# A change to a kernel

A Trainium2 kernel in raw Bass for eight cores. Each change is traced through the code before it is run; then its result is given, and at the end why.

## The inputs

From the reference program:

~~~python
kernel_name = 'mk_seq_postln_d1_jaxref_1024_7f197d'
~~~

The reference program's inputs, by name, type and shape, before any split over the cores:

~~~text
L0_attn_x: float32 [8, 2048, 1024]
L0_attn_W_qkv: float32 [3072, 1024]
L0_attn_b_qkv: float32 [3072]
L0_attn_W_gate: float32 [1024, 1024]
L0_attn_b_gate: float32 [1024]
L0_ffn_wqkv: float32 [2, 1024, 1536]
L0_ffn_q_scale: float32 [2, 64]
L0_ffn_k_scale: float32 [2, 64]
L0_ffn_wo: float32 [2, 512, 1024]
L0_ffn_ln_g: float32 [2, 1024]
L0_ffn_ln_b: float32 [2, 1024]
L0_ffn_w1: float32 [2, 1024, 5460]
L0_ffn_b1: float32 [2, 5460]
L0_ffn_w2: float32 [2, 2730, 1024]
L0_ffn_b2: float32 [2, 1024]
~~~

## The kernel

This version passes the check below. Parts that the changes do not touch are left out, as marked.

~~~python
import numpy as np
import ml_dtypes
from contextlib import ExitStack
import concourse.bass as bass
import concourse.mybir as mybir
from concourse.alu_op_type import AluOpType as OP
from concourse.bass_utils import run_bass_kernel_spmd
F32 = mybir.dt.float32
BF16 = mybir.dt.bfloat16
FP16 = mybir.dt.float16
AX = mybir.AxisListType
AF = mybir.ActivationFunctionType
BB = ml_dtypes.bfloat16
T, D, DJ = 2048, 1024, 8
NB, BT = 4, 512
XW = 16 + BT
HEADS, DH, INNER = 8, 64, 512
WIN = 512
HID = 2730
NPC = 22
TAIL = HID - 21 * 128
QK_SCALE = 8.0
NSTEP = 8
NSLOT = 5
NLOAD = 19
C_K, C_V, C_G, C_Q = 0, 8, 16, 24
C_L, C_LW = 32, 70
O_B1A, O_B1G, O_B2, O_LG, O_LB, O_KS, O_QS = 0, 22, 44, 52, 60, 68, 69
N_VEC = C_L + 2 * C_LW
SEM_NAMES = (
    "vec_in", "const_in", "x_in0", "x_in0b", "wa_kv0", "wa_q0", "x_in1", "x_in2", "x_in3", "wqkv_in", "wo_in", "tab_in",
    "slot_in0", "slot_in1", "slot_in2", "slot_in3", "slot_in4", "prep",
    "filled",
    "k_sb", "kv", "cum", "carry", "t1", "g_lin", "g_exp", "g_ln", "gate", "gated", "s_sum",
    "l_sq", "l_sum", "l_hi", "l_lo", "l_m2", "l_var", "l_ln", "l_rs", "l_mr", "l_mul", "l_ap", "h_mul", "h_ap", "hn", "halo",
    "x1_st0", "x1_st1", "x1_st2", "x1_st3",
    "z_sq", "ss_ln", "rn", "zn", "rot_a", "rot_b", "roped", "v_sb",
    "s_min", "p_exp", "den", "p_norm", "pt_a", "pt_b", "o_sb", "x2",
    "gelu", "hg", "x3",
    "x1_ld", "y_add", "out_st0", "out_st1", "out_st2", "out_st3",
) + tuple(f"wa_in{m}" for m in range(8))
def weave(main, side, lo=0.0, hi=1.0):
    out, n, k = [], len(main), 0
    for i, p in enumerate(main):
        out.append(p)
        f = ((i + 1) / n - lo) / (hi - lo)
        upto = len(side) if i == n - 1 else max(0, min(len(side), int(round(f * len(side)))))
        out += side[k:upto]
        k = max(k, upto)
    return out
def a0_pieces(b, m0=0, m1=DJ, split=False):
    return [(k, b, m, x) for m in range(m0, m1) for x in "GKVQ"
            for k in (("a0h", "a0") if split else ("a0",))]
def ln_stats(kind, i):
    out = [("lq", kind, i, 0)]
    for j in range(DJ):
        if j + 1 < DJ:
            out.append(("lq", kind, i, j + 1))
        out.append(("lst", kind, i, j))
    return out + [("lch", kind, i)]
def summed(kind, i):
    return kind == "F" and i > 0
def ln_sums(i):
    out = [("lq", "F", i, 0)]
    for j in range(1, DJ):
        out += [("lq", "F", i, j), ("lsum", "F", i, j)]
    return out + [("lhl", "F", i), ("lst", "F", i, 0), ("lst", "F", i, 1)]
def qkv_pieces(n):
    out = []
    for c in range(DJ + 3):
        if 2 <= c < DJ + 2:
            out.append(("zn", n, c - 2))
        if c < DJ:
            out.append(("qk", n, c))
        if c >= 3:
            out.append(("zs", n, c - 3))
        if 1 <= c <= DJ:
            out.append(("ss", n, c - 1))
        if c % 2 == 1 and c < DJ:
            out.append(("v", n, c // 2))
        if c >= 3:
            out.append(("ro", n, c - 3))
    return out
def a0_steps(b, m, x):
    if x == "G":
        return [("ag", b, m, s) for s in range(4)]
    return {"K": [("ak", b, m)], "V": [("dk", b, m, 0), ("dk", b, m, 1)], "Q": [("dq", b, m)]}[x]
def with_steps(pieces):
    out = []
    for p in pieces:
        out.append(p)
        if p[0] == "a0":
            out += a0_steps(*p[1:])
    return out
class FirstSteps:
    def __init__(self):
        self.wait = {"act": [], "dve": []}
        self.held, self.before = [], None
# ... lines 99 to 111 left out
    def needs(self, s):
        k, b, m = s[:3]
        g, last = (b, m), (b, m - 1)
        if k == "ag":
            return [("ag", *g, s[3] - 1)] if 0 < s[3] < 3 else \
                [("ag", *g, 2), ("dq", *last)] if s[3] else [("ag", *last, 3)]
        if k == "ak":
            return [("dk", *last, 0)]
        if k == "dk":
            return [("dk", *g, 0), ("dq", *last)] if s[3] else [("ak", *g), ("dk", *last, 1)]
        return [("dk", *g, 1), ("ag", *last, 3)]
    def give(self, out, s):
        q = self.wait["act" if s[0] in ("ag", "ak") else "dve"]
        if s not in q:
            return
        for d in self.needs(s):
            self.give(out, d)
        q.remove(s)
        if s in self.held:
            self.held.remove(s)
        out.append(s)
    def some(self, out, eng, upto):
        for s in self.wait[eng][:upto]:
            self.give(out, s)
def attn_pieces(n, fill=(), norm=(), then=()):
    out, k, kn = [], 0, 0
    first = FirstSteps()
    def spread(u, share):
        nonlocal k
        at = u + share if u < 16 else 16 + 1.6 * share if u == 16 else 17.6 + 0.4 * share
        upto = int(len(fill) * at / 18 + 1e-6)
        for p in fill[k:upto]:
            first.product(out, p)
        k = max(k, upto)
    for u in range(16 + 2):
# ... lines 147 to 149 left out
            out.append(("sc", n, u))
        spread(u, 0.57)
        first.some(out, "act", 2)
        if 1 <= u <= 16:
            out.append(("tp", n, u - 1, 0))
        if u == 17:
            spread(u, 1.0)
            out.extend(then)
        if u >= 2:
            out.append(("av", n, u - 2))
            if (u - 2) % 4 == 3:
                out.append(("ot", n, (u - 2) // 4))
        first.some(out, "dve", 3)
        upto = len(norm) * min(u, 16) // 16
        out.extend(norm[kn:upto])
        kn = upto
        spread(u, 1.0)
        if 1 <= u <= 16:
            out.append(("tp", n, u - 1, 1))
        first.some(out, "act", 2)
    first.some(out, "act", 99)
    first.some(out, "dve", 99)
    return out
def w1_pieces(n):
    return [("w1", n, c, x) for c in range(NPC - 1) for x in "ga"] + [("w1", n, NPC - 1, "t")]
def w2_pieces(n):
    return [("w2", n, dc, pc) for dc in range(DJ) for pc in range(NPC)]
# ... lines 177 to 179 left out
    w1 = [w1_pieces(n) for n in range(NSTEP)]
    wo = [[("wo", n, m) for m in range(DJ)] for n in range(NSTEP)]
# ... lines 182 to 192 left out
    o += with_steps(weave(q, weave(a0_pieces(3, 0, 2), lap[2], 0.0, 0.4))) + ln_stats("F", 0)
# ... lines 194 to 231 left out
class Prog:
    def __init__(self, nc):
        self.nc = nc
        self.st = ExitStack()
        self.order = build_order()
        self._number()
        self._declare_dram()
        self._alloc()
        self.S = {n: self.st.enter_context(nc.semaphore(n)) for n in SEM_NAMES}
    def _number(self):
        self.F, self.RB, self.SQ, self.LF = {}, {}, {}, {}
        self.LQ, self.LAP, self.HC, self.NAP = {}, {}, {}, {}
        self.AI = {}
        filled = sq = lq = ap = halo = hap = 0
# ... lines 246 to 248 left out
        for p in self.order:
# ... lines 250 to 253 left out
            if k in ("a0h", "v", "wo", "w1", "tp") or (k == "w2" and p[3] == 0) \
                    or (k == "a0" and p[1:] not in self.RB):
                if k == "tp":
                    r = 2
                elif k == "w1" or (k == "wo" and p[1]) or not attn:
                    r = banks[0]
                else:
                    r = next(x for x in banks if x != 2 and x not in opened)
                banks.remove(r)
                banks.append(r)
                if k in ("a0h", "w2"):
                    opened.add(r)
                self.RB[p[:3] if k == "w2" else p[1:] if k in ("a0", "a0h") else p] = r
            if k in ("a0", "lst", "qk", "ss", "zs", "v", "sc", "tp", "av", "wo", "w1") \
                    or (k == "w2" and p[3] == NPC - 1):
                filled += 1
                self.F[p] = filled
            if k == "a0" or (k == "w2" and p[3] == NPC - 1):
                opened.discard(self.RB[p[1:] if k == "a0" else p[:3]])
            if k in ("lq", "qk"):
                self.SQ[p] = sq % 4
                sq += 1
            if k == "lch":
                self.LQ[p[1:]] = lq
                self.LF[p[1:]] = len([1 for x in self.LF if summed(*x)])
                self.LAP[p[1:]] = ap
# ... lines 280 to 300 left out
    def _declare_dram(self):
        nc = self.nc
        def inp(name, shape, dt=F32):
            return nc.dram_tensor(name, shape, dt, kind="ExternalInput").ap()
        self.dx = inp("xT", [NB, 128, DJ * BT])
        self.dwa = inp("wa", [8, 128, 4096])
        self.dwqkv = inp("wqkv_i", [2, 128, 12288])
        self.dwo = inp("wo_i", [2, 128, 4096])
        self.dw1 = inp("w1_i", [2, 11, 128, 4096])
        self.dw2 = inp("w2_i", [2, DJ, 128, NPC * 128])
        self.dvec = inp("vecs", [128, N_VEC])
        self.dtab = inp("rope", [NB, 128, 4 * BT], FP16)
        self.dmask = inp("mask", [128, 256], BF16)
        self.deye = inp("eye", [128, 128], BF16)
        self.dones = inp("onem", [128, 128], BF16)
        self.dbd = inp("bd", [128, 128], BF16)
        self.dsw = inp("sw", [128, 128], FP16)
        self.dout = nc.dram_tensor("outT", [D, T], F32, kind="ExternalOutput").ap()
        self.dx1 = nc.dram_tensor("x1h", [NB, 128, DJ * BT], BF16, kind="Internal").ap()
    def sb(self, name, cols, dtype=BF16):
        return self.st.enter_context(self.nc.sbuf_tensor(name, [128, cols], dtype))
    def _alloc(self):
        self.XT = self.sb("XT", DJ * NB * XW)
        self.WA = self.sb("WA", 8 * 4096)
        self.WQKV = self.sb("WQKV", 12288)
        self.WO = self.sb("WO", 4096)
        self.KT = self.sb("KT", 4 * 2 * BT, FP16)
        self.V = self.sb("V", 8 * BT)
        self.QT = self.sb("QT", 4 * BT, FP16)
        self.OT = self.QT[:].bitcast(BF16)
        self.TAB = self.sb("TAB", 4 * BT, FP16)
        self.SQB = self.sb("SQB", 4 * BT)
        self.RN = self.sb("RN", 2 * BT, F32)
        self.ZN = self.sb("ZN", 2 * BT, FP16)
        self.RA = self.sb("RA", 2 * BT, FP16)
        self.RBT = self.sb("RBT", BT, FP16)
        self.P = self.sb("P", 2 * 1280)
        self.PT = self.sb("PT", 2 * 1280)
        f = self.P[:].bitcast(F32)
        self.SUMS = [f[:, BT * k:BT * (k + 1)] for k in range(2)]
        self.HILO = [[self.PT[:, BT * (2 * s + k):BT * (2 * s + k + 1)] for k in range(2)]
                     for s in range(2)]
        self.MASK = self.sb("MASK", 256)
        self.NM = self.sb("NM", 4, F32)
        self.DEN = self.sb("DEN", 4, F32)
        self.RC = self.sb("RC", 2, F32)
        self.V1 = self.sb("V1", BT, F32)
        self.R = self.sb("R", BT, F32)
# ... lines 349 to 356 left out
        f = self.X1[:].bitcast(F32)
        self.KV, self.CS, self.E = f[:, 0:512], f[:, 512:1024], f[:, 1024:1536]
        self.T1, self.T2 = self.X1[:, 3072:3584], self.X1[:, 3584:4096]
        self.KB, self.GS = self.GT[:, 0:512], self.GT[:, 512:1024]
        self.VEC = self.sb("VEC", N_VEC, F32)
        self.GB = self.sb("GB", 8, F32)
        self.QS = self.sb("QS", 2, F32)
        self.CAR = self.sb("CAR", 8, F32)
        self.CST = self.sb("CST", 4, F32)
        self.ONEM = self.sb("ONEM", 128)
        self.BD = self.sb("BD", 128)
        self.EYE = self.sb("EYE", 128)
        self.SW = self.sb("SW", 128, FP16)
        ps = self.st.enter_context(self.nc.psum_tensor("pR", [128, 3 * 512], F32))
        self.pS = self.st.enter_context(self.nc.psum_tensor("pS", [128, 2048], F32))
        self.pO = self.st.enter_context(self.nc.psum_tensor("pO", [128, 512], F32))
        self.ring = [ps[:, 512 * k:512 * (k + 1)] for k in range(3)]
        self.pT = ps[:, 1024:1536].bitcast(BF16)
        self.XTv = self.XT[:].rearrange("p (j b n) -> p j b n", j=DJ, b=NB)
    def x(self, j, b, shift=0):
        o = (j * NB + b) * XW + 16 - shift
        return self.XT[:, o:o + BT]
    def xs(self, j, b):
        return self.x(j, b, 1 if j >= 4 else 0)
    def xj(self, j0, j1, b, shift=0):
        return self.XTv[:, j0:j1, b, 16 - shift:XW - shift]
    def zbuf(self, t, c):
        return t[:, BT * (c % 2):BT * (c % 2 + 1)]
    def slot(self, i):
        return self.WA[:, 4096 * (i % NSLOT):4096 * (i % NSLOT + 1)]
    def hg(self, c):
        o = 4096 * NSLOT + 512 * c
        return self.WA[:, o:o + 512]
    def sbank(self, k):
        return self.pS[:, 512 * k:512 * (k + 1)]
    def vec(self, l, o):
        c = C_L + C_LW * l + o
        return self.VEC[:, c:c + 1]
    def kt(self, g, slot, lo, hi):
        o = (g * 2 + slot) * BT
        return self.KT[:, o + lo:o + hi]
    def asum(self, b):
        return self.HN if b == 1 else self.SB
    def lsrc(self, kind, i, j):
        if kind == "A":
            return self.asum(i)[:, BT * j:BT * (j + 1)]
        if kind == "F":
            return self.xs(j, i % NB)
        return self.x(j, i)
    @staticmethod
    def window(n, t):
        return (4 - t if n % NB else 0), t + 1
    def pe(self, e):
        S, F = self.S, self.F
        free = [None, None, None]
        halved = None
        n_sc = n_zn = n_ss = n_ro = n_ln = n_ot = 0
        for p in self.order:
            k = p[0]
            if p in self.RB:
                r = self.RB[p]
                if free[r]:
                    e.wait_ge(S[free[r][0]], free[r][1])
                bank = self.ring[r]
            if k in ("a0", "a0h"):
                _, b, m, x = p
                i = self.AI[b, m]
                r = self.RB[p[1:]]
                bank = self.ring[r]
# ... lines 426 to 438 left out
                        e.wait_ge(S["x_in0b"], 16)
                    ins = e.matmul(bank, self.WA[:, w0 + 128 * j:w0 + 128 * (j + 1)], self.x(j, b),
                                   start=(j == 0), stop=(j == DJ - 1))
                if k == "a0h":
                    halved = p[1:]
                else:
                    ins.then_inc(S["filled"], 1)
                    free[r] = ({"K": "k_sb", "V": "kv", "G": "g_lin", "Q": "t1"}[x], i + 1)
            elif k == "lst":
                _, kind, i, j = p
                q = self.LQ[kind, i]
                if j == 0:
                    e.wait_ge(S["const_in"], 80)
                    if n_sc:
                        e.wait_ge(S["p_exp"], 2 * n_sc)
                    if n_zn:
                        e.wait_ge(S["zn"], n_zn)
                        e.wait_ge(S["ss_ln"], n_ss)
                    if q:
                        e.wait_ge(S["l_mr"], q)
                n_ln = q + 1
                if summed(kind, i):
                    e.wait_ge(S["l_lo"] if j else S["l_hi"], 2 * self.LF[kind, i] + 2)
                    for s in range(2):
                        ins = e.matmul(self.sbank(2 + s), self.ONEM[:], self.HILO[s][j],
# ... lines 464 to 472 left out
            elif k == "qk":
                _, n, c = p
                l, b = n // NB, n % NB
                if c == 0:
# ... lines 477 to 487 left out
                    if n_sc:
                        e.wait_ge(S["p_exp"], 2 * n_sc)
                if c == 2 and n_ln:
                    e.wait_ge(S["l_mr"], n_ln)
                if c >= 3:
                    e.wait_ge(S["zn"], 8 * n + c - 2)
                elif n:
                    e.wait_ge(S["zn"], 8 * n)
                for j in range(DJ):
                    o = 1024 * c + 128 * j
# ... lines 498 to 500 left out
            elif k == "ss":
                _, n, c = p
                e.wait_ge(S["z_sq"], 8 * n + c + 1)
                if c == 0:
                    if n_ln:
                        e.wait_ge(S["l_mr"], n_ln)
                if n_ss:
                    e.wait_ge(S["ss_ln"], n_ss)
                q = self.SQ["qk", n, c]
                e.matmul(self.sbank(3), self.BD[:], self.SQB[:, BT * q:BT * (q + 1)],
                         start=True, stop=True).then_inc(S["filled"], 1)
                n_ss += 1
            elif k == "ro":
                n_ro += 1
            elif k == "zs":
                _, n, c = p
                e.wait_ge(S["zn"], 8 * n + c + 1)
                if n_ro:
                    e.wait_ge(S["rot_b"], n_ro)
                if c == 0 and n_ot:
                    e.wait_ge(S["o_sb"], n_ot)
                e.matmul(self.pO[:], self.SW[:], self.zbuf(self.ZN, c),
                         start=True, stop=True).then_inc(S["filled"], 1)
                n_zn += 1
            elif k == "v":
                _, n, t = p
                b = n % NB
                for j in range(DJ):
                    ins = e.matmul(bank, self.xs(j, b)[:, 128 * t:128 * (t + 1)],
                                   self.WQKV[:, 8192 + 512 * j:8192 + 512 * (j + 1)],
                                   start=(j == 0), stop=(j == DJ - 1))
                ins.then_inc(S["filled"], 1)
                free[r] = ("v_sb", 4 * n + t + 1)
            elif k == "sc":
                _, n, u = p
# ... lines 536 to 545 left out
                for hd in range(2):
                    if u == 0:
                        e.wait_ge(S["zn"], 8 * n + 8)
                        if hd:
                            e.wait_ge(S["ss_ln"], 8 * n + 8)
                    if hd and n_ln:
                        e.wait_ge(S["l_mr"], n_ln)
                    if n_sc:
                        e.wait_ge(S["p_exp"], 2 * n_sc - 1 + hd)
                    for m0, o in edges:
                        e.matmul(self.pS[:, 1024 * hd + o:1024 * hd + o + 128], self.EYE[:],
                                 self.MASK[:, m0:m0 + 128], start=True, stop=False)
                if t == 0:
                    e.wait_ge(S["roped"], 8 * n + 2 * g + 2)
                for i, (kslot, lo, hi, o) in enumerate(parts):
                    ends = i == len(parts) - 1 or parts[i + 1][3] // 512 > o // 512
# ... lines 562 to 568 left out
            elif k == "tp":
                _, n, u, hd = p
                U = 16 * n + u
# ... lines 572 to 576 left out
                                      self.EYE[:])
                ins.then_inc(S["filled"], 1)
                free[2] = ("pt_b" if hd else "pt_a", U + 1)
            elif k == "av":
                _, n, u = p
                g, t = u // 4, u % 4
                U = 16 * n + u
                if u < 4:
                    e.wait_ge(S["v_sb"], 4 * n + t + 1)
                if t == 0:
                    if n_ot:
                        e.wait_ge(S["o_sb"], n_ot)
                    e.wait_ge(S["rot_b"], n_ro)
                e.wait_ge(S["pt_a"], U + 1)
                e.wait_ge(S["pt_b"], U + 1)
                before, own = self.window(n, t)
                nch = before + own
                for kc in range(nch):
                    vt = 4 * (1 - n % 2) + t + kc if kc < before else 4 * (n % 2) + kc - before
                    for hd in range(2):
                        o = 1280 * (U % 2) + 128 * (nch * hd + kc)
                        ins = e.matmul(self.pO[64 * hd:64 * hd + 64, 128 * t:128 * (t + 1)],
                                       self.V[:, BT * vt + 64 * (2 * g + hd):
                                              BT * vt + 64 * (2 * g + hd + 1)],
                                       self.PT[:, o:o + 128], start=(kc == 0), stop=(kc == nch - 1))
# ... lines 602 to 604 left out
            elif k == "wo":
                _, n, m = p
                if m == 0:
                    e.wait_ge(S["o_sb"], 4 * n + 4)
                    e.wait_ge(S["wo_in"], 16 * (n // NB + 1))
                for g in range(4):
# ... lines 611 to 646 left out
    def act(self, e):
        S, F = self.S, self.F
# ... lines 649 to 651 left out
        for p in self.order:
            k = p[0]
            if k == "ak":
                _, b, m = p
                i = self.AI[b, m]
                e.wait_ge(S["filled"], F["a0", b, m, "K"])
                if i:
                    e.wait_ge(S["kv"], i)
                e.activation(self.KB, self.ring[self.RB[b, m, "K"]], AF.Identity,
                             bias=self.VEC[:, C_K + m:C_K + m + 1]).then_inc(S["k_sb"], 1)
            elif k == "ag":
                _, b, m, step = p
                i = self.AI[b, m]
                if step == 0:
                    e.wait_ge(S["filled"], F["a0", b, m, "G"])
                    if i:
                        e.wait_ge(S["gate"], i)
# ... lines 669 to 700 left out
            elif k == "lhl":
                _, kind, i = p
                f = self.LF[kind, i]
                e.wait_ge(S["filled"], F["av", i, 15])
                for s in range(2):
                    e.wait_ge(S["l_sum"], 14 * f + 13 + s)
# ... lines 707 to 723 left out
            elif k == "qk":
# ... lines 725 to 729 left out
                e.activation(self.SQB[:, BT * s:BT * (s + 1)], self.sbank(c % 3),
                             AF.Square).then_inc(S["z_sq"], 1)
                sq_user[s] = ("filled", F["ss", n, c])
            elif k == "ss":
# ... lines 734 to 737 left out
                if m >= 2:
                    e.wait_ge(S["zn"], m - 1)
                e.activation(rn, self.sbank(3), AF.Ln, bias=self.CST[:, 2:3]).then_inc(S["ss_ln"], 1)
                e.wait_ge(S["ss_ln"], m + 1)
                e.activation(rn, rn, AF.Exp, scale=-0.5).then_inc(S["rn"], 1)
            elif k == "v":
                _, n, t = p
                vt = 4 * (n % 2) + t
                e.wait_ge(S["filled"], F[p])
                e.copy(self.V[:, BT * vt:BT * (vt + 1)],
                       self.ring[self.RB[p]]).then_inc(S["v_sb"], 1)
            elif k == "sc":
                _, n, u = p
                U = 16 * n + u
                w = 128 * sum(self.window(n, u % 4))
                for hd in range(2):
                    cc = 2 * (U % 2) + hd
                    e.wait_ge(S["s_min"], 2 * U + hd + 1)
                    if hd == 0 and U >= 2:
                        e.wait_ge(S["filled"], F["tp", n, u - 2, 1] if u >= 2 else F["tp", n - 1, u + 14, 1])
                    e.activation(self.P[:, 1280 * (U % 2) + w * hd:1280 * (U % 2) + w * (hd + 1)],
                                 self.pS[:, 1024 * hd:1024 * hd + w], AF.Exp,
                                 bias=self.NM[:, cc:cc + 1], scale=-1.0,
                                 accum_out=self.DEN[:, cc:cc + 1]).then_inc(S["p_exp"], 1)
            elif k == "tp" and p[3] == 1:
                _, n, u, _ = p
                U = 16 * n + u
# ... lines 765 to 768 left out
            elif k == "ot":
                _, n, g = p
                e.wait_ge(S["filled"], F["av", n, 4 * g + 3])
                e.copy(self.OT[:, BT * g:BT * (g + 1)], self.pO[:]).then_inc(S["o_sb"], 1)
            elif k == "w1" and p[3] != "a":
                _, n, c, x = p
# ... lines 775 to 785 left out
    def dve(self, e):
        S, F = self.S, self.F
        halo = 0
        e.wait_ge(S["vec_in"], 16)
        e.tensor_scalar(self.GB[:], self.VEC[:, C_G:C_G + 8], 80.0, None,
                        op0=OP.add).then_inc(S["prep"], 1)
        for l in range(2):
            e.tensor_scalar_mul(self.QS[:, l:l + 1], self.vec(l, O_QS),
# ... lines 794 to 799 left out
        for p in self.order:
            k = p[0]
            if k == "dk" and p[3] == 0:
                _, b, m, _ = p
                i = self.AI[b, m]
                e.wait_ge(S["filled"], F["a0", b, m, "V"])
                e.wait_ge(S["k_sb"], i + 1)
                if i:
                    e.wait_ge(S["cum"], i)
                e.scalar_tensor_tensor(self.KV, self.ring[self.RB[b, m, "V"]],
                                       self.VEC[:, C_V + m:C_V + m + 1], self.KB,
                                       op0=OP.add, op1=OP.mult).then_inc(S["kv"], 1)
            elif k == "dk":
                _, b, m, _ = p
# ... lines 814 to 819 left out
                e.tensor_tensor_scan(self.CS, self.CST[:, 1:2].broadcast_to((128, BT)), self.KV,
                                     self.CAR[:, m:m + 1] if b else 0.0,
                                     op0=OP.mult, op1=OP.add).then_inc(S["cum"], 1)
                e.wait_ge(S["cum"], i + 1)
                e.tensor_copy(self.CAR[:, m:m + 1], self.CS[:, BT - 1:BT]).then_inc(S["carry"], 1)
            elif k == "dq":
                _, b, m = p
                i = self.AI[b, m]
                e.wait_ge(S["filled"], F["a0", b, m, "Q"])
                e.wait_ge(S["cum"], i + 1)
                if i:
                    e.wait_ge(S["gated"], i)
                e.scalar_tensor_tensor(self.T1, self.ring[self.RB[b, m, "Q"]],
                                       self.VEC[:, C_Q + m:C_Q + m + 1], self.CS,
                                       op0=OP.add, op1=OP.mult).then_inc(S["t1"], 1)
            elif k == "lch":
                _, kind, i = p
                q = self.LQ[kind, i]
                e.wait_ge(S["l_m2"], q + 1)
                e.scalar_tensor_tensor(self.V1[:], self.sbank(3), 1e-5, self.V1[:],
                                       op0=OP.add, op1=OP.subtract).then_inc(S["l_var"], 1)
                e.wait_ge(S["l_rs"], q + 1)
                if self.HAP[kind, i]:
# ... lines 843 to 845 left out
                if kind == "F":
                    e.tensor_tensor(self.MRH, self.sbank(2), self.RH,
                                    op=OP.mult).then_inc(S["l_mr"], 1)
                else:
                    e.tensor_tensor(self.MR[:], self.sbank(2), self.R[:],
                                    op=OP.mult).then_inc(S["l_mr"], 1)
            elif k == "lsum":
                _, kind, i, j = p
                f = self.LF[kind, i]
                if j == 1:
                    e.wait_ge(S["filled"], F["tp", i, 15, 1])
                    e.wait_ge(S["x2"], 8 * i + 8)
                if j == 4 and i % NB:
                    e.wait_ge(S["halo"], self.HC["x2", i])
                for s in range(2):
                    def term(j):
                        t = self.SQ["lq", kind, i, j]
                        return self.SQB[:, BT * t:BT * (t + 1)] if s else self.lsrc(kind, i, j)
# ... lines 864 to 867 left out
                    e.tensor_tensor(self.SUMS[s], term(0) if j == 1 else self.SUMS[s], term(j),
                                    op=OP.add).then_inc(S["l_sum"], 1)
            elif k == "lhl":
                _, kind, i = p
                f = self.LF[kind, i]
                for s in range(2):
                    e.wait_ge(S["l_hi"], 2 * f + 1 + s)
                    e.tensor_tensor(self.HILO[s][1], self.SUMS[s], self.HILO[s][0],
                                    op=OP.subtract).then_inc(S["l_lo"], 1)
            elif k == "lap":
                _, b, j = p
# ... lines 879 to 882 left out
                e.tensor_tensor(tmp, self.asum(b)[:, BT * j:BT * (j + 1)], self.R[:],
                                op=OP.mult).then_inc(S["l_mul"], 1)
                e.wait_ge(S["l_mul"], a)
                e.wait_ge(S["l_mr"], self.LQ["A", b] + 1)
                e.tensor_tensor(self.x(j, b), tmp, self.MR[:],
                                op=OP.subtract).then_inc(S["l_ap"], 1)
                if j == DJ - 1 and b < NB - 1:
                    e.wait_ge(S["l_ap"], a)
# ... lines 891 to 893 left out
            elif k == "hn":
# ... lines 895 to 898 left out
                if step == 0:
                    if n == 0:
                        e.wait_ge(S["l_ap"], self.NAP["lap", 1, 7])
                    else:
                        e.wait_ge(S["filled"], F["w1", n - 1, NPC - 1, "t"])
                    e.wait_ge(S["l_rs"], self.LQ["F", n] + 1)
                    e.wait_ge(S["x2"], 8 * n + 8)
                    if j >= 4 and b:
                        e.wait_ge(S["halo"], self.HC["x2", n])
                    e.tensor_tensor(hj, self.xs(j, b), self.RH, op=OP.mult).then_inc(S["h_mul"], 1)
                elif step == 1:
                    e.wait_ge(S["h_mul"], a)
                    e.wait_ge(S["l_mr"], self.LQ["F", n] + 1)
                    e.tensor_tensor(hj, hj, self.MRH, op=OP.subtract).then_inc(S["h_ap"], 1)
                else:
                    e.wait_ge(S["h_ap"], a)
                    e.tensor_scalar(hj, hj, self.vec(l, O_LG + j), self.vec(l, O_LB + j),
                                    op0=OP.mult, op1=OP.add).then_inc(S["hn"], 1)
            elif k == "zn":
                _, n, c = p
                l, m = n // NB, 8 * n + c
                e.wait_ge(S["rn"], m + 1)
                zn, ra = self.zbuf(self.ZN, c), self.zbuf(self.RA, c)
                if m >= 2:
                    e.wait_ge(S["roped"], m - 1)
                scale = self.vec(l, O_KS) if c % 2 == 0 else self.QS[:, l:l + 1]
                e.scalar_tensor_tensor(zn, self.sbank(c % 3), scale,
                                       self.RN[:, BT * (c % 2):BT * (c % 2 + 1)],
                                       op0=OP.mult, op1=OP.mult).then_inc(S["zn"], 1)
                e.wait_ge(S["zn"], m + 1)
                if c == 0:
                    e.wait_ge(S["tab_in"], 16 * (n + 1))
                o = BT * (2 if c % 2 == 0 else 0)
                e.tensor_tensor(ra, zn, self.TAB[:, o:o + BT],
                                op=OP.mult).then_inc(S["rot_a"], 1)
            elif k == "ro":
                _, n, c = p
                m = 8 * n + c
                g = c // 2
                o = BT * (3 if c % 2 == 0 else 1)
                e.wait_ge(S["filled"], F["zs", n, c])
                if m:
                    e.wait_ge(S["roped"], m)
                e.tensor_tensor(self.RBT[:], self.pO[:], self.TAB[:, o:o + BT],
                                op=OP.mult).then_inc(S["rot_b"], 1)
                e.wait_ge(S["rot_a"], m + 1)
                e.wait_ge(S["rot_b"], m + 1)
                dst = self.kt(g, n % 2, 0, BT) if c % 2 == 0 else self.QT[:, BT * g:BT * (g + 1)]
                e.tensor_tensor(dst, self.zbuf(self.RA, c), self.RBT[:], op=OP.add).then_inc(S["roped"], 1)
            elif k == "sc":
                _, n, u = p
                U = 16 * n + u
                w = 128 * sum(self.window(n, u % 4))
                for hd in range(2):
                    cc = 2 * (U % 2) + hd
                    if hd == 0:
                        e.wait_ge(S["filled"], F[p])
                    if hd == 0 and U >= 2:
                        e.wait_ge(S["p_exp"], 2 * U - 2)
                    e.tensor_reduce(self.NM[:, cc:cc + 1], self.pS[:, 1024 * hd:1024 * hd + w],
                                    axis=AX.X, op=OP.min).then_inc(S["s_min"], 1)
            elif k == "nm":
                _, n, u = p
                U = 16 * n + u
# ... lines 963 to 969 left out
                for hd in range(2):
                    o = 1280 * (U % 2) + w * hd
                    e.tensor_scalar(self.P[:, o:o + w], self.P[:, o:o + w], self.RC[:, hd:hd + 1],
                                    None, op0=OP.mult).then_inc(S["p_norm"], 1)
            elif k == "tp" and p[3] == 0:
                _, n, u, _ = p
                U = 16 * n + u
# ... lines 977 to 980 left out
            elif k == "wo":
# ... lines 982 to 994 left out
                e.tensor_tensor(self.x(m, b), self.ring[self.RB[p]], self.x(m, b),
                                op=OP.add).then_inc(S["x2"], 1)
            elif k == "hal":
                _, n = p
                b = n % NB
                e.wait_ge(S["halo"], halo)
                if b < NB - 1:
                    e.wait_ge(S["filled"], max(F["qk", n + 1, 7], F["v", n + 1, 3]))
                    e.wait_ge(S["x2"], 8 * n + 8)
                    e.tensor_copy(self.XTv[:, 4:8, b + 1, 15:16],
# ... lines 1005 to 1012 left out
            elif k == "w1" and p[3] != "g":
# ... lines 1014 to 1019 left out
                e.scalar_tensor_tensor(self.hg(c)[0:wd, :], self.ring[self.RB[p]][0:wd, :],
                                       self.vec(n // NB, O_B1A + c)[0:wd, :],
                                       self.GT[0:wd, g0:g0 + BT],
                                       op0=OP.add, op1=OP.mult).then_inc(S["hg"], 1)
            elif k == "w2" and p[3] == NPC - 1:
                _, n, dc, _ = p
# ... lines 1026 to 1034 left out
                e.scalar_tensor_tensor(xt, self.ring[self.RB[p[:3]]], self.vec(n // NB, O_B2 + dc), xt,
                                       op0=OP.add, op1=OP.add).then_inc(S["x3"], 1)
            elif k == "yadd":
                _, b, h = p
# ... lines 1039 to 1044 left out
                e.tensor_tensor(xv, xv, self.X1[:, 2048 * h:2048 * (h + 1)].rearrange(
                    "p (j n) -> p j n", j=4), op=OP.add).then_inc(S["y_add"], 1)
            elif k == "yap":
                _, b, j = p
                a = self.NAP[p]
                u = 2 * b + j // 4
                for jj in ((0, 1) if j == 0 else (j + 1,) if j + 1 < DJ else ()):
                    e.wait_ge(S["l_ap"], a - 1)
                    e.tensor_tensor(self.TMP[:, BT * (jj % 2):BT * (jj % 2 + 1)], self.x(jj, b),
                                    self.R[:], op=OP.mult).then_inc(S["l_mul"], 1)
                e.wait_ge(S["l_mul"], a)
                e.wait_ge(S["l_mr"], self.LQ["Y", b] + 1)
                if u:
                    e.wait_ge(S[f"out_st{j % 4}"], 16 * u)
                e.tensor_tensor(self.OB[:, BT * (j % 4):BT * (j % 4 + 1)],
                                self.TMP[:, BT * (j % 2):BT * (j % 2 + 1)], self.MR[:],
                                op=OP.subtract).then_inc(S["l_ap"], 1)
    def pool(self, e):
        S, F = self.S, self.F
        def x_load(b):
            e.dma_start(out=self.xj(0, DJ, b),
                        in_=self.dx[b].rearrange("p (j n) -> p j n", j=DJ)).then_inc(S[f"x_in{b}"], 16)
        def wqkv_load(l):
            for c in range(3):
                e.dma_start(out=self.WQKV[:, 4096 * c:4096 * (c + 1)],
                            in_=self.dwqkv[l][:, 4096 * c:4096 * (c + 1)]).then_inc(S["wqkv_in"], 16)
        def slot_load(i):
            n, q = i // NLOAD, i % NLOAD
            l, sem = n // NB, S[f"slot_in{i % NSLOT}"]
            if q < 11:
                w = 4096 if q < 10 else 3072
                e.dma_start(out=self.slot(i)[:, 0:w], in_=self.dw1[l, q][:, 0:w]).then_inc(sem, 16)
            else:
                e.dma_start(out=self.slot(i)[:, 0:128 * NPC],
                            in_=self.dw2[l, q - 11]).then_inc(sem, 16)
        def wa_load(m, lo, hi, sem):
            e.dma_start(out=self.WA[:, 4096 * m + lo:4096 * m + hi],
                        in_=self.dwa[m][:, lo:hi]).then_inc(S[sem], 16)
# ... lines 1083 to 1096 left out
        for p in self.order:
            k = p[0]
            if k == "dq":
# ... lines 1100 to 1103 left out
                if i:
                    e.wait_ge(S["s_sum"], i)
                e.tensor_tensor(self.T2, self.T1, self.GS, op=OP.mult).then_inc(S["gated"], 1)
                e.wait_ge(S["gated"], i + 1)
                if b > 1:
                    e.wait_ge(S["l_ap"], self.NAP["lap", 2 * b - 4, m])
                e.tensor_tensor(self.asum(b)[:, BT * m:BT * (m + 1)], self.T2, self.x(m, b),
                                op=OP.add).then_inc(S["s_sum"], 1)
                if b == NB - 1 and m < NSLOT:
                    e.wait_ge(S["filled"], F["a0", b, m, "Q"])
                    slot_load(m)
            elif k == "w1" and ((p[2] % 2 == 1 and p[3] == "a") or p[3] == "t"):
# ... lines 1116 to 1119 left out
            elif k == "w2" and p[3] == NPC - 1:
                if p[1] == 2 and p[2] == 0:
                    e.wait_ge(S["filled"], F["wo", 3, 7])
                    e.dma_start(out=self.WO[:], in_=self.dwo[1]).then_inc(S["wo_in"], 16)
                e.wait_ge(S["filled"], F[p])
                i = NLOAD * p[1] + 11 + p[2] + NSLOT
                if i < NLOAD * NSTEP:
                    slot_load(i)
            elif k == "sc" and p[1] == 3 and p[2] == 0:
                e.wait_ge(S["filled"], max(F["qk", 3, 7], F["v", 3, 3]))
                wqkv_load(1)
    def sp(self, e):
        S = self.S
        def x1_load(b):
            e.dma_start(out=self.X1[:], in_=self.dx1[b]).then_inc(S["x1_ld"], 16)
        e.dma_start(out=self.VEC[:], in_=self.dvec).then_inc(S["vec_in"], 16)
        e.dma_start(out=self.ONEM[:], in_=self.dones).then_inc(S["const_in"], 16)
        e.dma_start(out=self.BD[:], in_=self.dbd).then_inc(S["const_in"], 16)
        e.dma_start(out=self.EYE[:], in_=self.deye).then_inc(S["const_in"], 16)
        e.dma_start(out=self.SW[:], in_=self.dsw).then_inc(S["const_in"], 16)
        e.dma_start(out=self.MASK[:], in_=self.dmask).then_inc(S["const_in"], 16)
        e.dma_start(out=self.TAB[:], in_=self.dtab[0]).then_inc(S["tab_in"], 16)
        for p in self.order:
            k = p[0]
            if k == "lap" and p[2] == DJ - 1:
                b = p[1]
                e.wait_ge(S["l_ap"], self.NAP[p])
                e.dma_start(out=self.dx1[b].rearrange("p (j n) -> p j n", j=DJ),
                            in_=self.xj(0, DJ, b)).then_inc(S[f"x1_st{b}"], 16)
            elif k == "ro" and p[2] == 7 and p[1] + 1 < NSTEP:
                n = p[1] + 1
                e.wait_ge(S["roped"], 8 * n)
                e.dma_start(out=self.TAB[:], in_=self.dtab[n % NB]).then_inc(S["tab_in"], 16)
            elif k == "w1" and p[1] >= NB and p[2] == 0 and p[3] == "g":
                b = p[1] - NB
                e.wait_ge(S[f"x1_st{b}"], 16)
                if b == 0:
                    e.wait_ge(S["s_sum"], 32)
                else:
                    e.wait_ge(S["y_add"], 2 * b)
                x1_load(b)
            elif k == "yap":
# ... lines 1162 to 1169 left out
    def build(self):
        with self.nc.Block() as blk:
            blk.sync(self.sp)
            blk.gpsimd(self.pool)
            blk.tensor(self.pe)
            blk.vector(self.dve)
            blk.scalar(self.act)
        self.st.close()
def make_consts():
    c = {}
    q, k = np.arange(128)[:, None], np.arange(128)[None, :]
    bad = np.concatenate([k < q, k > q], axis=1)
    c["mask"] = np.where(bad, 1e30, 0.0).astype(np.float32).astype(BB)
    c["eye"] = np.eye(128, dtype=np.float32).astype(BB)
    c["onem"] = np.full((128, 128), 1.0 / D, np.float32).astype(BB)
    a = np.arange(128)
    c["bd"] = (a[:, None] // 64 == a[None, :] // 64).astype(np.float32).astype(BB)
    swap = (a // 64) * 64 + (a % 64 + 32) % 64
    c["sw"] = (a[:, None] == swap[None, :]).astype(np.float16)
    half = np.arange(0, DH, 2, dtype=np.float64)
    inv_freq = 1.0 / 10000.0 ** (half / DH)
    tt = np.arange(T, dtype=np.float64)
    freqs = np.concatenate([tt[:, None] * inv_freq[None, :]] * 2, axis=1)
    base = (half + 0.4 * DH) / (1.4 * DH)
    power = (tt - T // 2) / (WIN // 2)
    scale = np.concatenate([base[None, :] ** power[:, None]] * 2, axis=1)
    sgn = np.where(np.arange(DH) < 32, -1.0, 1.0)
    cs, sn = np.cos(freqs), np.sin(freqs) * sgn
    tabs = np.stack([cs * scale, sn * scale, cs / scale, sn / scale])
    tabs = np.concatenate([tabs, tabs], axis=2).transpose(2, 0, 1)
    c["rope"] = np.ascontiguousarray(
        tabs.reshape(128, 4, NB, BT).transpose(2, 0, 1, 3).reshape(NB, 128, 4 * BT)).astype(np.float16)
    return c
def build_and_run(in_maps):
    nc = bass.Bass("TRN2", target_bir_lowering=False, dynamic_dma_scratch_size=8192)
    Prog(nc).build()
    return run_bass_kernel_spmd(nc, in_maps, core_ids=list(range(len(in_maps))))
def make_in_maps(L0_attn_x, L0_attn_W_qkv, L0_attn_b_qkv, L0_attn_W_gate, L0_attn_b_gate,
# ... lines 1208 to 1220 left out
    wo = np.ascontiguousarray(
        np.asarray(L0_ffn_wo).reshape(2, 4, 128, D).transpose(0, 2, 1, 3).reshape(2, 128, 4096))
    w1 = np.asarray(L0_ffn_w1).reshape(2, DJ, 128, 2 * HID).transpose(0, 2, 1, 3)
# ... lines 1224 to 1239 left out
    for l in range(2):
# ... lines 1241 to 1248 left out
        v[:, O_KS] = np.tile(np.asarray(L0_ffn_k_scale)[l], 2)
        v[:, O_QS] = np.tile(np.asarray(L0_ffn_q_scale)[l], 2)
# ... lines 1251 to 1255 left out
def kernel(**inputs):
    in_maps = make_in_maps(**inputs)
    res = build_and_run(in_maps)
    return np.stack([np.asarray(r["outT"]).T for r in res.results])
~~~

## The check

Each version is built for the chip and then run in the instruction-level simulator with its race detector on. The run must end, and the outputs must be finite and agree with the reference within bounds. A version can fail by a data race, a semaphore race, a deadlock, NaN or inf, wrong values, a read of memory that it has not written, or a refusal by the build. The simulator fills memory that was never written with NaN and refuses most reads of bytes that still belong to an earlier tile.

## Change 1, to the kernel above

~~~diff
--- before.py
+++ after.py
@@ -34,7 +34,7 @@
     "k_sb", "kv", "cum", "carry", "t1", "g_lin", "g_exp", "g_ln", "gate", "gated", "s_sum",
     "l_sq", "l_sum", "l_hi", "l_lo", "l_m2", "l_var", "l_ln", "l_rs", "l_mr", "l_mul", "l_ap", "h_mul", "h_ap", "hn", "halo",
     "x1_st0", "x1_st1", "x1_st2", "x1_st3",
-    "z_sq", "ss_ln", "rn", "zn", "rot_a", "rot_b", "roped", "v_sb",
+    "z_sq", "ss_ln", "rn", "zn", "zs_in", "rot_a", "rot_b", "roped", "v_sb",
     "s_min", "p_exp", "den", "p_norm", "pt_a", "pt_b", "o_sb", "x2",
     "gelu", "hg", "x3",
     "x1_ld", "y_add", "out_st0", "out_st1", "out_st2", "out_st3",
@@ -67,19 +67,17 @@
     return out + [("lhl", "F", i), ("lst", "F", i, 0), ("lst", "F", i, 1)]
 def qkv_pieces(n):
     out = []
-    for c in range(DJ + 3):
-        if 2 <= c < DJ + 2:
+    for c in range(DJ + 2):
+        if 4 <= c:
+            out.append(("ro", n, c - 4))
+        if 2 <= c:
             out.append(("zn", n, c - 2))
         if c < DJ:
             out.append(("qk", n, c))
-        if c >= 3:
-            out.append(("zs", n, c - 3))
         if 1 <= c <= DJ:
             out.append(("ss", n, c - 1))
         if c % 2 == 1 and c < DJ:
             out.append(("v", n, c // 2))
-        if c >= 3:
-            out.append(("ro", n, c - 3))
     return out
 def a0_steps(b, m, x):
     if x == "G":
@@ -159,6 +157,8 @@
             out.append(("av", n, u - 2))
             if (u - 2) % 4 == 3:
                 out.append(("ot", n, (u - 2) // 4))
+        if 1 <= u <= 2:
+            out.append(("ro", n, 5 + u))
         first.some(out, "dve", 3)
         upto = len(norm) * min(u, 16) // 16
         out.extend(norm[kn:upto])
@@ -264,7 +264,7 @@
                 if k in ("a0h", "w2"):
                     opened.add(r)
                 self.RB[p[:3] if k == "w2" else p[1:] if k in ("a0", "a0h") else p] = r
-            if k in ("a0", "lst", "qk", "ss", "zs", "v", "sc", "tp", "av", "wo", "w1") \
+            if k in ("a0", "lst", "qk", "ss", "v", "sc", "tp", "av", "wo", "w1") \
                     or (k == "w2" and p[3] == NPC - 1):
                 filled += 1
                 self.F[p] = filled
@@ -314,7 +314,6 @@
         self.deye = inp("eye", [128, 128], BF16)
         self.dones = inp("onem", [128, 128], BF16)
         self.dbd = inp("bd", [128, 128], BF16)
-        self.dsw = inp("sw", [128, 128], FP16)
         self.dout = nc.dram_tensor("outT", [D, T], F32, kind="ExternalOutput").ap()
         self.dx1 = nc.dram_tensor("x1h", [NB, 128, DJ * BT], BF16, kind="Internal").ap()
     def sb(self, name, cols, dtype=BF16):
@@ -333,7 +332,7 @@
         self.RN = self.sb("RN", 2 * BT, F32)
         self.ZN = self.sb("ZN", 2 * BT, FP16)
         self.RA = self.sb("RA", 2 * BT, FP16)
-        self.RBT = self.sb("RBT", BT, FP16)
+        self.ZS = self.sb("ZS", 2 * BT, FP16)
         self.P = self.sb("P", 2 * 1280)
         self.PT = self.sb("PT", 2 * 1280)
         f = self.P[:].bitcast(F32)
@@ -366,7 +365,6 @@
         self.ONEM = self.sb("ONEM", 128)
         self.BD = self.sb("BD", 128)
         self.EYE = self.sb("EYE", 128)
-        self.SW = self.sb("SW", 128, FP16)
         ps = self.st.enter_context(self.nc.psum_tensor("pR", [128, 3 * 512], F32))
         self.pS = self.st.enter_context(self.nc.psum_tensor("pS", [128, 2048], F32))
         self.pO = self.st.enter_context(self.nc.psum_tensor("pO", [128, 512], F32))
@@ -410,7 +408,7 @@
         S, F = self.S, self.F
         free = [None, None, None]
         halved = None
-        n_sc = n_zn = n_ss = n_ro = n_ln = n_ot = 0
+        n_sc = n_zn = n_ss = n_ln = n_ot = 0
         for p in self.order:
             k = p[0]
             if p in self.RB:
@@ -448,7 +446,7 @@
                 _, kind, i, j = p
                 q = self.LQ[kind, i]
                 if j == 0:
-                    e.wait_ge(S["const_in"], 80)
+                    e.wait_ge(S["const_in"], 64)
                     if n_sc:
                         e.wait_ge(S["p_exp"], 2 * n_sc)
                     if n_zn:
@@ -510,17 +508,7 @@
                 e.matmul(self.sbank(3), self.BD[:], self.SQB[:, BT * q:BT * (q + 1)],
                          start=True, stop=True).then_inc(S["filled"], 1)
                 n_ss += 1
-            elif k == "ro":
-                n_ro += 1
-            elif k == "zs":
-                _, n, c = p
-                e.wait_ge(S["zn"], 8 * n + c + 1)
-                if n_ro:
-                    e.wait_ge(S["rot_b"], n_ro)
-                if c == 0 and n_ot:
-                    e.wait_ge(S["o_sb"], n_ot)
-                e.matmul(self.pO[:], self.SW[:], self.zbuf(self.ZN, c),
-                         start=True, stop=True).then_inc(S["filled"], 1)
+            elif k == "zn":
                 n_zn += 1
             elif k == "v":
                 _, n, t = p
@@ -586,7 +574,6 @@
                 if t == 0:
                     if n_ot:
                         e.wait_ge(S["o_sb"], n_ot)
-                    e.wait_ge(S["rot_b"], n_ro)
                 e.wait_ge(S["pt_a"], U + 1)
                 e.wait_ge(S["pt_b"], U + 1)
                 before, own = self.window(n, t)
@@ -921,6 +908,7 @@
                 zn, ra = self.zbuf(self.ZN, c), self.zbuf(self.RA, c)
                 if m >= 2:
                     e.wait_ge(S["roped"], m - 1)
+                    e.wait_ge(S["zs_in"], 64 * (m - 1))
                 scale = self.vec(l, O_KS) if c % 2 == 0 else self.QS[:, l:l + 1]
                 e.scalar_tensor_tensor(zn, self.sbank(c % 3), scale,
                                        self.RN[:, BT * (c % 2):BT * (c % 2 + 1)],
@@ -936,15 +924,14 @@
                 m = 8 * n + c
                 g = c // 2
                 o = BT * (3 if c % 2 == 0 else 1)
-                e.wait_ge(S["filled"], F["zs", n, c])
-                if m:
-                    e.wait_ge(S["roped"], m)
-                e.tensor_tensor(self.RBT[:], self.pO[:], self.TAB[:, o:o + BT],
+                e.wait_ge(S["zs_in"], 64 * (m + 1))
+                zs = self.zbuf(self.ZS, c)
+                e.tensor_tensor(zs, zs, self.TAB[:, o:o + BT],
                                 op=OP.mult).then_inc(S["rot_b"], 1)
                 e.wait_ge(S["rot_a"], m + 1)
                 e.wait_ge(S["rot_b"], m + 1)
                 dst = self.kt(g, n % 2, 0, BT) if c % 2 == 0 else self.QT[:, BT * g:BT * (g + 1)]
-                e.tensor_tensor(dst, self.zbuf(self.RA, c), self.RBT[:], op=OP.add).then_inc(S["roped"], 1)
+                e.tensor_tensor(dst, self.zbuf(self.RA, c), zs, op=OP.add).then_inc(S["roped"], 1)
             elif k == "sc":
                 _, n, u = p
                 U = 16 * n + u
@@ -1136,7 +1123,6 @@
         e.dma_start(out=self.ONEM[:], in_=self.dones).then_inc(S["const_in"], 16)
         e.dma_start(out=self.BD[:], in_=self.dbd).then_inc(S["const_in"], 16)
         e.dma_start(out=self.EYE[:], in_=self.deye).then_inc(S["const_in"], 16)
-        e.dma_start(out=self.SW[:], in_=self.dsw).then_inc(S["const_in"], 16)
         e.dma_start(out=self.MASK[:], in_=self.dmask).then_inc(S["const_in"], 16)
         e.dma_start(out=self.TAB[:], in_=self.dtab[0]).then_inc(S["tab_in"], 16)
         for p in self.order:
@@ -1146,6 +1132,16 @@
                 e.wait_ge(S["l_ap"], self.NAP[p])
                 e.dma_start(out=self.dx1[b].rearrange("p (j n) -> p j n", j=DJ),
                             in_=self.xj(0, DJ, b)).then_inc(S[f"x1_st{b}"], 16)
+            elif k == "zn":
+                _, n, c = p
+                m = 8 * n + c
+                e.wait_ge(S["zn"], m + 1)
+                if m >= 2:
+                    e.wait_ge(S["roped"], m - 1)
+                zn, zs = self.zbuf(self.ZN, c), self.zbuf(self.ZS, c)
+                for q in range(4):
+                    e.dma_start(out=zs[32 * q:32 * q + 32, :],
+                                in_=zn[32 * (q ^ 1):32 * (q ^ 1) + 32, :]).then_inc(S["zs_in"], 16)
             elif k == "ro" and p[2] == 7 and p[1] + 1 < NSTEP:
                 n = p[1] + 1
                 e.wait_ge(S["roped"], 8 * n)
@@ -1184,8 +1180,6 @@
     c["onem"] = np.full((128, 128), 1.0 / D, np.float32).astype(BB)
     a = np.arange(128)
     c["bd"] = (a[:, None] // 64 == a[None, :] // 64).astype(np.float32).astype(BB)
-    swap = (a // 64) * 64 + (a % 64 + 32) % 64
-    c["sw"] = (a[:, None] == swap[None, :]).astype(np.float16)
     half = np.arange(0, DH, 2, dtype=np.float64)
     inv_freq = 1.0 / 10000.0 ** (half / DH)
     tt = np.arange(T, dtype=np.float64)
~~~

### Trace

1. The diff, hunk by hunk.
   - `SEM_NAMES`: adds `zs_in`.
   - `qkv_pieces`: drops `zs`, runs c from 0 to 9, emits `ro c-4` ahead of `zn c-2`.
   - `attn_pieces`: emits `ro 6` at u=1 and `ro 7` at u=2.
   - `_number`: `zs` no longer counts in `filled`.
   - DRAM and SBUF: input `sw` and tile `SW` go; `RBT` (512 fp16) becomes `ZS` (1024 fp16).
   - `pe`: the swap matmul into `pO` goes, with its waits; `const_in` 80 becomes 64; `n_zn` is counted at `zn`; the `rot_b` wait in `av` goes.
   - `dve`: `zn` also waits `zs_in` at 64*(m-1); `ro` waits `zs_in` at 64*(m+1) and works in place in `ZS`.
   - `sp`: loses the SW load; at each `zn` piece issues four DMAs, each +16 on `zs_in`.
   - `make_consts`: drops `sw`.

2. Constants. The remaining `const_in` loads are ONEM, BD, EYE and MASK: 4*16 = 64, which equals the new wait. TAB uses `tab_in`. This closes.

3. Does the DMA swap equal the old matmul? The old `sw[a, b]` is one where a = swap[b], so output row b was `zn[swap(b)]`, with blocks 0↔1 and 2↔3 of 32 rows. The new DMAs write `zs[32q:32q+32]` from `zn[32(q^1):...]`: q=0 takes 32–63, q=1 takes 0–31, q=2 takes 96–127, q=3 takes 64–95. Same permutation, both sides fp16, both SBUF, partitions in dim 0. The operands are legal. In `ro` both inputs and the output start at partition 0 in SBUF.

4. `pO` without `zs`. The writers left are the `av` matmuls, which at t=0 wait `o_sb` at `n_ot`; `ot` reads after `F["av", n, 4g+3]`. The removed `rot_b` wait protected the DVE read of `pO` in `ro`, which now reads `ZS`. So the removed waits guarded accesses that are gone. The printed uses of `n_ro` and `F["zs"]` are all removed; lines left out cannot be checked.

5. Order on the queues, for n=0. Is there a cycle? Trips: c=2 gives zn0, c=3 gives zn1, c=4 gives ro0 then zn2, c=5 gives ro1, zn3, and c=9 gives ro5, zn7. Then attention gives ro6 and ro7. `zn m` waits `roped` m-1, meaning ro m-2, which stands before it. SP at zn m waits `zn` m+1 and `roped` m-1, both produced by earlier pieces. `ro m` waits the DMAs of zn m, also earlier. For zn at m=8 the required ro6 stands in the previous attention. In `sc`, t=0 waits `roped` 8n+2g+2: for g=3 that is 8n+8 at u=12, after ro7 at u=2. No cycle appears in the printed lines.

6. Buffer reuse, taking each count at its intended meaning. DMA m writes `ZS[m%2]`, last used by ro m-2: SP waits `roped` m-1. zn m overwrites `ZN[m%2]`, read by the DVE rot_a multiply of m-2 (ordered through `rot_a` in ro m-2) and by DMA group m-2. The reader DMA is covered by `zs_in` 64*(m-1) if that count truly means groups 0 through m-2. The TAB reload waits `roped` 8n, after ro7. All this rests on what a `zs_in` count proves.

7. So the question: can `zs_in` >= 64*(m+1) hold with group m unfinished? One semaphore serves every group. SP issues group m+1 after
   `e.wait_ge(S["zn"], m + 1)` and `e.wait_ge(S["roped"], m - 1)`
   with m replaced by m+1: `zn` m+2 and `roped` m. Neither waits for group m's DMAs. Nothing else printed in that branch does.

8. First trip. Groups 0 and 1 need only `zn` 1 and `zn` 2; the m>=2 branch is skipped for both. On DVE, zn0 and zn1 both come before ro0, and zn1's `zs_in` wait is skipped too. So SP can issue eight DMAs, potentially 128 on `zs_in`, before ro0's `wait_ge(zs_in, 64)` is satisfied. That 64 may be made of 48 from group 0 plus 16 from group 1, or of partial engine increments from both. ro0 then multiplies `ZS[0]` in place while a DMA of group 0 may still be writing it.

9. Does the SP queue order close this? The Trainium skill's DMA page says completion is not FIFO per issuing engine, and that two DMAs in flight sharing one semaphore let a wait pass before the first has fully landed; it recommends one semaphore per in-flight slot. Here the groups are 32-partition copies, each split over several engines. The queue therefore gives no cover.

10. Middle trip, m=4. ro4 waits 320. zn5 stands before ro4 on DVE and group 5 is issued once `zn` 6 and `roped` 4 (ro3 done) hold. Neither implies that group 4 has landed. Groups 4 and 5 can both feed the 320. Does zn5's own `zs_in` wait help? It asks for 64*4 = 256, meaning groups 0–3, not group 4. Likewise, that 256 may be met with increments of group 4.

11. Last trip of a step, m=7 at n=0. Group 8 waits `zn` 9, which zn8 produces in the next step after ro7 on DVE. So ro7's 512 can only be met by groups 0–7, all increments issued by then: that wait is sound. For ro6, group 7 can be in flight, so its 448 is ambiguous. Seven of the eight waits in each step suffer from it.

12. Neighbours. The in-place multiply is followed by `wait_ge(rot_b, m+1)` before the add, which covers the DVE read after write. `RA` is reused in zn m after `roped` m-1. SBUF grows by 1024 bytes for `ZS` less 256 for `SW`, or 768 bytes per partition; part of `_alloc` is left out, so no total can be formed.

13. Weighing. Values, operands, queue order and constants hold. The fault met first is at ro0: a wait on `zs_in` that increments from group 0 and group 1 can both satisfy, with a data race on `ZS` as its consequence. The ambiguity of the semaphore is structural, since nothing orders group 1's increments after ro0's wait; stale data depends on timing. The forecast is a report of a semaphore race on `zs_in`, with a reported data race as the nearest alternative and a pass only if the simulator treats same-queue DMAs as completing in order.

Verdict before the run: it fails with a semaphore race (chance of passing: 13 in 100).

### Result

The version failed with a semaphore race.

~~~text
SemaphoreRace: DVE (I-13990) waits for semaphore $153 zs_in >= 64, which can be met by SP (I-55) (incremented it to 16), SP (I-56) (incremented it to 32), SP (I-57) (incremented it to 48), SP (I-58) (incremented it to 64) and also by SP (I-60) (incremented it to 80), SP (I-61) (incremented it to 96), SP (I-62) (incremented it to 112), SP (I-63) (incremented it to 128): on hardware the wait may pass after either.
~~~

## Trying a fix

Steps 7 and 8 found it. The message's `zs_in >= 64` is the wait of ro0 on DVE (I-13990); SP I-55 to I-58 are group 0 and I-60 to I-63 are group 1, which reach 128 on the same semaphore. A repair needs one semaphore per `ZS` half, in all three uses.

~~~diff
--- before.py
+++ after.py
@@ -35,5 +35,5 @@
     "l_sq", "l_sum", "l_hi", "l_lo", "l_m2", "l_var", "l_ln", "l_rs", "l_mr", "l_mul", "l_ap", "h_mul", "h_ap", "hn", "halo",
     "x1_st0", "x1_st1", "x1_st2", "x1_st3",
-    "z_sq", "ss_ln", "rn", "zn", "zs_in", "rot_a", "rot_b", "roped", "v_sb",
+    "z_sq", "ss_ln", "rn", "zn", "zs_in0", "zs_in1", "rot_a", "rot_b", "roped", "v_sb",
     "s_min", "p_exp", "den", "p_norm", "pt_a", "pt_b", "o_sb", "x2",
     "gelu", "hg", "x3",
@@ -909,5 +909,5 @@
                 if m >= 2:
                     e.wait_ge(S["roped"], m - 1)
-                    e.wait_ge(S["zs_in"], 64 * (m - 1))
+                    e.wait_ge(S[f"zs_in{m % 2}"], 64 * (m // 2))
                 scale = self.vec(l, O_KS) if c % 2 == 0 else self.QS[:, l:l + 1]
                 e.scalar_tensor_tensor(zn, self.sbank(c % 3), scale,
@@ -925,5 +925,5 @@
                 g = c // 2
                 o = BT * (3 if c % 2 == 0 else 1)
-                e.wait_ge(S["zs_in"], 64 * (m + 1))
+                e.wait_ge(S[f"zs_in{m % 2}"], 64 * (m // 2 + 1))
                 zs = self.zbuf(self.ZS, c)
                 e.tensor_tensor(zs, zs, self.TAB[:, o:o + BT],
@@ -1142,5 +1142,5 @@
                 for q in range(4):
                     e.dma_start(out=zs[32 * q:32 * q + 32, :],
-                                in_=zn[32 * (q ^ 1):32 * (q ^ 1) + 32, :]).then_inc(S["zs_in"], 16)
+                                in_=zn[32 * (q ^ 1):32 * (q ^ 1) + 32, :]).then_inc(S[f"zs_in{m % 2}"], 16)
             elif k == "ro" and p[2] == 7 and p[1] + 1 < NSTEP:
                 n = p[1] + 1
~~~

Group m+2 shares a semaphore with group m, but SP issues it only after `roped` m+1, so after the wait of ro m; the wait of `zn` m+2 also stands before it. Each wait then asks for all increments issued so far on its semaphore. The counts 64*(m//2) and 64*(m//2+1) match. One more semaphore should fit. The remaining risk is a second race, through ordering that the removed `zs` wait supplied; `ss` likely supplies it still. Chance of passing: 85 in 100.

The patched version passed the check.

The run confirms that the split counts end the report and that no second race, deadlock or wrong value shows; it was not run on a chip. The patch cures the fault. It gives up neither the DMA swap nor the overlap of groups m and m+1, and costs one semaphore. The ordering credited to `ss` rests partly on left-out lines; the pass agrees with it. No other printed place needs mending. Two semaphores are one repair and not, as the try says, the only one: SP could also wait for group m's full count before it issues group m+1, at the price of the overlap.

## Why change 1 failed

The deciding rule is on the Trainium skill's DMA page: DMAs in flight that share a semaphore can satisfy a wait before the earlier one has landed, unless the wait takes their total, so the page recommends one semaphore per in-flight slot. Before the change no DMA stood here: the swap was one matmul per piece, its increment of `filled` came in PE order, and `ro` waited for `F["zs", n, c]`. By that page a chip is exposed to stale `ZS` reads too (not run).

The trace in hindsight. The forecast was right. Steps 7 and 8 decided it, and both hold: the message names a wait for 64, which only `ro` 0 and, after it, `zn` 2 make. Recounted: 64 for `const_in`, 64 per group, 320 at `ro` 4, 256 at `zn` 5, 448 at `ro` 6, 512 at `ro` 7 and 768 bytes all hold.

Step 5 is wrong in one detail: the `zn` m+1 that SP waits for is produced by DVE in the same piece, `zn` m, and not in an earlier one. This makes no cycle, since DVE's part of the piece does not wait for the DMAs that SP issues in it.

Step 11's "after ro7 on DVE", and step 5's placing of `ro` 6 before `zn` 8, rest on how `build_order` joins the steps, which is partly left out. Step 13's doubt about in-order completion is settled for this pair: the checker does not accept it. The patched version runs without the race on `ZS` that step 8 feared.

To carry over. When a change puts double-buffered DMA groups on one counting semaphore, check whether the next group's increments are ordered after the wait for the previous group, or after the increments which that wait counts. If they are ordered after neither, add such an order, or give each in-flight buffer its own semaphore and recount thresholds per buffer.
